# A change to a kernel

A Trainium2 kernel in Tile for eight cores. Each change is traced through the code before it is run; then its result is given, and at the end why.

## The inputs

From the reference program:

~~~python
kernel_name = 'mk_adaln_d1_jaxref_r8_ef8d47'
~~~

The reference program's inputs, by name, type and shape, before any split over the cores:

~~~text
L0_attn_x: bfloat16 [16, 256, 128]
L0_attn_inW_f: bfloat16 [512, 128]
L0_attn_convW_f: bfloat16 [256, 1, 4]
L0_attn_convB_f: bfloat16 [256]
L0_attn_xpW_f: bfloat16 [40, 256]
L0_attn_dtW_f: bfloat16 [256, 8]
L0_attn_dtB_f: bfloat16 [256]
L0_attn_Alog_f: bfloat16 [256, 16]
L0_attn_Dp_f: bfloat16 [256]
L0_attn_outW_f: bfloat16 [128, 256]
L0_attn_inW_b: bfloat16 [512, 128]
L0_attn_convW_b: bfloat16 [256, 1, 4]
L0_attn_convB_b: bfloat16 [256]
L0_attn_xpW_b: bfloat16 [40, 256]
L0_attn_dtW_b: bfloat16 [256, 8]
L0_attn_dtB_b: bfloat16 [256]
L0_attn_Alog_b: bfloat16 [256, 16]
L0_attn_Dp_b: bfloat16 [256]
L0_attn_outW_b: bfloat16 [128, 256]
L0_ffn_router_w: bfloat16 [8, 128]
L0_ffn_w1: bfloat16 [8, 128, 256]
L0_ffn_w2: bfloat16 [8, 256, 128]
L0_c: bfloat16 [16, 128]
L0_wmod: bfloat16 [128, 768]
~~~

## The kernel

This version passes the check below.

~~~python
from concourse import mybir
import concourse.bass as bass
AF = mybir.ActivationFunctionType
ALU = mybir.AluOpType
BF = mybir.dt.bfloat16
F32 = mybir.dt.float32
U32 = mybir.dt.uint32
def input_shard_spec():
    ax = ("core_a", "core_b", "hbm")
    return {"L0_attn_x": (ax, None, None), "L0_c": (ax, None)}
def kernel(tc, ins, outs):
    nc = tc.nc
    I = {k[3:]: v for k, v in ins.items()}
    out = outs[0]
    S = ("f", "b")
    W = lambda name, s: I[f"attn_{name}_{s}"]
    with tc.sbuf_pool(name="const", bufs=1) as cp, \
            tc.sbuf_pool(name="work", bufs=1) as wp, \
            tc.tile_pool(name="scratch", bufs=1, space=bass.MemoryType.DRAM) as dp, \
            tc.tile_pool(name="psum", bufs=2, space=bass.MemoryType.PSUM) as pp:
        def big(name):
            return pp.tile([128, 1024], F32, name=name, tag="big")
        def acc(name):
            return pp.tile([128, 512], F32, name=name, tag="acc")
        def misc(name):
            return pp.tile([128, 512], F32, name=name, tag="misc")
        def k1(shape, dt, name):
            return wp.tile(shape, dt, name=name, tag="k1", bufs=14)
        with tc.manual_schedule():
            body(nc, tc, I, S, W, out, cp, wp, dp, big, acc, misc, k1)
def body(nc, tc, I, S, W, out, cp, wp, dp, big, acc, misc, k1):
    crow = cp.tile([2, 128], BF, name="crow")
    rowsA = cp.tile([4, 128], BF, name="rowsA")
    rowsB = cp.tile([8, 128], BF, name="rowsB")
    x_sb = cp.tile([128, 4, 128], BF, name="x_sb")
    cw = cp.tile([128, 4, 4], BF, name="cw")
    wmod = cp.tile([128, 768], BF, name="wmod")
    al = cp.tile([128, 4, 16], BF, name="al")
    w1 = cp.tile([128, 8, 256], BF, name="w1")
    w2 = cp.tile([128, 16, 128], BF, name="w2")
    rw = cp.tile([8, 128], BF, name="rw")
    inw, xpn, dtn, own = {}, {}, {}, {}
    for s in S:
        inw[s] = k1([128, 4, 128], BF, f"inw_{s}")
        xpn[s] = cp.tile([40, 256], BF, name=f"xpn_{s}")
        dtn[s] = cp.tile([128, 2, 8], BF, name=f"dtn_{s}")
        own[s] = cp.tile([128, 256], BF, name=f"own_{s}")
    def ld_cw(eng, i):
        eng.dma_start(out=cw[:, 2 * i:2 * i + 2, :],
                      in_=W("convW", S[i])[:, :, :].rearrange("(c p) o k -> p c (o k)", p=128))
    def ld_row(eng, t, r, ap):
        eng.dma_start(out=t[r:r + 2, :], in_=ap.rearrange("(c p) -> c p", c=2))
    def ld_inw(s):
        nc.sync.dma_start(out=inw[s][:], in_=W("inW", s)[:, :].rearrange("(c p) d -> p c d", p=128))
    def ld_small(i):
        s = S[i]
        nc.sync.dma_start(out=xpn[s][:], in_=W("xpW", s)[:, :])
        nc.sync.dma_start(out=dtn[s][:], in_=W("dtW", s)[:, :].rearrange("(c p) r -> p c r", p=128))
        nc.sync.dma_start(out=al[:, 2 * i:2 * i + 2, :], in_=W("Alog", s)[:, :].rearrange("(c p) n -> p c n", p=128))
    nc.sync.dma_start(out=x_sb[:].rearrange("p (b j) d -> p b (j d)", b=2),
                      in_=I["attn_x"][:, :, :].rearrange("b (p j) d -> p b (j d)", j=2))
    nc.sync.dma_start(out=crow[:], in_=I["c"][:, :])
    ld_cw(nc.sync, 0)
    ld_inw("f")
    nc.sync.dma_start(out=wmod[:], in_=I["wmod"][:, :])
    ld_small(0)
    ld_inw("b")
    ld_cw(nc.sync, 1)
    ld_small(1)
    for r, (nm, s) in enumerate((("convB", "b"), ("dtB", "b"), ("Dp", "f"), ("Dp", "b"))):
        ld_row(nc.sync, rowsB, 2 * r, W(nm, s)[:])
    for s in S:
        nc.sync.dma_start(out=own[s][:], in_=W("outW", s)[:, :])
    nc.sync.dma_start(out=rw[:], in_=I["ffn_router_w"][:, :])
    ones = cp.tile([128, 128], F32, name="ones")
    nc.vector.memset(ones[:], 1.0)
    ident = cp.tile([128, 128], BF, name="ident")
    identf = cp.tile([128, 128], F32, name="identf")
    for t in (ident, identf):
        nc.gpsimd.affine_select(t[:], ones[:], pattern=[[1, 128]], compare_op=ALU.is_equal,
                                fill=0.0, base=0, channel_multiplier=-1)
    ld_row(nc.gpsimd, rowsA, 0, W("convB", "f")[:])
    ld_row(nc.gpsimd, rowsA, 2, W("dtB", "f")[:])
    warm = cp.tile([128, 512], BF, name="warm")
    nc.vector.memset(warm[:], 0.0)
    hpad = cp.tile([128, 2, 262], BF, name="hpad")
    nc.vector.memset(hpad[:, :, 0:3], 0.0)
    nc.vector.memset(hpad[:, :, 259:262], 0.0)
    nhalf = cp.tile([128, 4], F32, name="nhalf")
    nc.vector.memset(nhalf[:], -0.5)
    xpT, dtT = {}, {}
    for s in S:
        xpT[s] = cp.tile([128, 2, 48], BF, name=f"xpT_{s}")
        dtT[s] = cp.tile([8, 256], BF, name=f"dtT_{s}")
        nc.vector.memset(xpT[s][:, :, 24:32], 0.0)
    pw = big("ps_warm")
    def warmup(n, w=512):
        for _ in range(n):
            nc.tensor.matmul(pw[:, 0:w], lhsT=warm[:, 0:128], rhs=warm[:, 0:w], start=True, stop=True)
    warmup(5)
    diagc = {0: None, 1: None}
    for i in range(2):
        diagc[i] = wp.tile([128, 2, 4, 128], BF, name=f"diagc{i}", tag="k2", bufs=2)
    def mk_diagc(i, cs):
        for c in cs:
            nc.gpsimd.affine_select(diagc[i][:, c, :, :], cw[:, 2 * i + c, :].unsqueeze(2).to_broadcast([128, 4, 128]),
                                    pattern=[[0, 4], [1, 128]], compare_op=ALU.is_equal,
                                    fill=0.0, base=0, channel_multiplier=-1)
    csil = cp.tile([128, 2], F32, name="csil")
    ps = misc("ps_c")
    nc.tensor.matmul(ps[:, 0:2], lhsT=crow[:], rhs=ident[0:2, 0:2], start=True, stop=True)
    nc.scalar.activation(csil[:], ps[:, 0:2], AF.Silu)
    mk_diagc(0, (0,))
    st = wp.tile([128, 4, 6], F32, name="st")
    mv = wp.tile([128, 4, 2], F32, name="mv")
    ve = wp.tile([128, 4], F32, name="ve")
    rstd = wp.tile([128, 4], F32, name="rstd")
    for b in range(2):
        for j in (2 * b, 2 * b + 1):
            nc.vector.bn_stats(st[:, j, :], x_sb[:, j, :])
        for j in (2 * b, 2 * b + 1):
            nc.vector.bn_aggr(mv[:, j, :], st[:, j, :])
        nc.vector.tensor_scalar_add(ve[:, 2 * b:2 * b + 2], mv[:, 2 * b:2 * b + 2, 1], 1e-5)
        nc.gpsimd.tensor_tensor(rstd[:, 2 * b:2 * b + 2], ve[:, 2 * b:2 * b + 2], nhalf[:, 0:2], ALU.pow)
        if b == 0:
            mk_diagc(0, (1,))
    mk_diagc(1, (0, 1))
    cs3 = cp.tile([128, 3, 2], BF, name="cs3")
    cr = wp.tile([128, 2, 2], F32, name="cr")
    nc.vector.tensor_copy(cs3[:, 0, :], csil[:])
    nc.vector.tensor_sub(cr[:, 0, :], csil[:], cs3[:, 0, :])
    nc.vector.tensor_copy(cs3[:, 1, :], cr[:, 0, :])
    nc.vector.tensor_sub(cr[:, 1, :], cr[:, 0, :], cs3[:, 1, :])
    nc.vector.tensor_copy(cs3[:, 2, :], cr[:, 1, :])
    psm = big("ps_mod")
    mod = cp.tile([128, 12], F32, name="mod")
    sc1 = cp.tile([128, 4], F32, name="sc1")
    sa = lambda b: mod[:, b:b + 1]
    sb = lambda b: mod[:, 6 + b:7 + b]
    def mod_mm(js):
        for j in js:
            for k in range(3):
                nc.tensor.matmul(psm[:, 2 * j:2 * j + 2], lhsT=wmod[:, 128 * j:128 * j + 128], rhs=cs3[:, k, :],
                                 start=(k == 0), stop=(k == 2))
    cxw, zw = {}, {}
    for s in S:
        cxw[s] = cp.tile([128, 2, 4, 128], BF, name=f"cxw_{s}")
        zw[s] = cp.tile([128, 256], BF, name=f"zw_{s}")
    def prep_conv(i, c, eng):
        s = S[i]
        ps = acc("ps_cx")
        nc.tensor.matmul(ps[:], lhsT=inw[s][:, c, :], rhs=diagc[i][:, c, :, :].rearrange("p k e -> p (k e)"),
                         start=True, stop=True)
        eng(cxw[s][:, c, :, :].rearrange("p k e -> p (k e)"), ps[:])
    def prep_z(s, eng, pool):
        ps = pool("ps_zw")
        for c in range(2):
            nc.tensor.matmul(ps[:, 128 * c:128 * c + 128], lhsT=inw[s][:, 2 + c, :], rhs=ident[:],
                             start=True, stop=True)
        eng(zw[s][:], ps[:, 0:256])
    def prep_small(i, eng, pool):
        s = S[i]
        ps = pool("ps_xp")
        for c in range(2):
            nc.tensor.matmul(ps[:, 40 * c:40 * c + 40], lhsT=xpn[s][:, 128 * c:128 * c + 128],
                             rhs=ident[0:40, 0:40], start=True, stop=True)
        for c in range(2):
            nc.tensor.matmul(ps[0:8, 128 + 128 * c:256 + 128 * c], lhsT=dtn[s][:, c, :], rhs=ident[:],
                             start=True, stop=True)
        pv = ps[:, 0:80].rearrange("p (c e) -> p c e", c=2)
        eng(xpT[s][:, :, 0:24], pv[:, :, 0:24])
        eng(xpT[s][:, :, 32:48], pv[:, :, 24:40])
        eng(dtT[s][:], ps[0:8, 128:384])
    xh = wp.tile([128, 4, 128], BF, name="xh")
    def ln_x(b):
        for j in range(2):
            q = 2 * b + j
            nc.vector.tensor_scalar(xh[:, q, :], x_sb[:, q, :], mv[:, q, 0:1], rstd[:, q:q + 1],
                                    ALU.subtract, ALU.mult)
    def ln_T(b, ps):
        for j in range(2):
            nc.tensor.matmul(ps[:, 128 * j:128 * j + 128], lhsT=xh[:, 2 * b + j, :], rhs=ident[:], start=True, stop=True)
    def ln_h(b, ps):
        nc.vector.tensor_scalar(hpad[:, b, 3:259].rearrange("p (t j) -> p j t", j=2),
                                ps[:, 0:256].rearrange("p (j t) -> p j t", j=2),
                                sc1[:, b:b + 1], sa(b), ALU.mult, ALU.add)
    vecA = cp.tile([128, 4], F32, name="vecA")
    vecB = cp.tile([128, 8], F32, name="vecB")
    convB = lambda i, c: vecA[:, c:c + 1] if i == 0 else vecB[:, c:c + 1]
    dtB = lambda i, c: vecA[:, 2 + c:3 + c] if i == 0 else vecB[:, 2 + c:3 + c]
    Dp = lambda i, c: vecB[:, 4 + 2 * i + c:5 + 2 * i + c]
    warmup(1)
    prep_conv(0, 0, nc.scalar.copy)
    ln_x(0)
    ps0 = misc("ps_xT")
    ln_T(0, ps0)
    mod_mm((0, 1))
    nc.vector.tensor_scalar_add(sc1[:, 0:2], psm[:, 2:4], 1.0)
    nc.vector.tensor_copy(mod[:, 0:2], psm[:, 0:2])
    ln_h(0, ps0)
    prep_conv(0, 1, nc.scalar.copy)
    ps = acc("ps_rowsA")
    nc.tensor.matmul(ps[:, 0:4], lhsT=rowsA[:], rhs=ident[0:4, 0:4], start=True, stop=True)
    nc.scalar.copy(vecA[:], ps[:, 0:4])
    ln_x(1)
    ps1 = misc("ps_xT")
    ln_T(1, ps1)
    ln_h(1, ps1)
    u, sz, delta, duT, dtt, dB, cbc, ct, Bt = {}, {}, {}, {}, {}, {}, {}, {}, {}
    for s in S:
        for c in range(2):
            u[s, c] = cp.tile([128, 512], BF, name=f"u_{s}{c}")
            delta[s, c] = cp.tile([128, 512], F32, name=f"delta_{s}{c}")
            sz[s, c] = cp.tile([128, 512], BF, name=f"sz_{s}{c}")
        dtt[s] = cp.tile([8, 512], BF, name=f"dtt_{s}")
        ct[s] = cp.tile([48, 512], BF, name=f"ct_{s}")
        Bt[s] = cp.tile([128, 4, 16], BF, name=f"Bt_{s}")
    def bsl(bs):
        return slice(256 * bs[0], 256 * bs[-1] + 256)
    def u_mm(i, c, bs, ps):
        s = S[i]
        for n, b in enumerate(bs):
            for k in range(4):
                o = k if s == "f" else 6 - k
                nc.tensor.matmul(ps[:, 256 * n:256 * n + 256], lhsT=cxw[s][:, c, k, :], rhs=hpad[:, b, o:o + 256],
                                 start=(k == 0), stop=(k == 3))
    def u_silu(i, c, bs, ps):
        nc.scalar.activation(u[S[i], c][:, bsl(bs)], ps[:, 0:256 * len(bs)], AF.Silu, bias=convB(i, c))
    def z_mm(s, c, ps):
        nc.tensor.matmul(ps[:], lhsT=zw[s][:, 128 * c:128 * c + 128], rhs=hpad[:, :, 3:259], start=True, stop=True)
    def z_silu(s, c, ps):
        nc.scalar.activation(sz[s, c][:], ps[:], AF.Silu)
    def dc_mm(s, bs, ps):
        for c in range(2):
            nc.tensor.matmul(ps[0:48, 0:256 * len(bs)], lhsT=xpT[s][:, c, :], rhs=u[s, c][:, bsl(bs)],
                             start=(c == 0), stop=(c == 1))
    def dtt_cp(s, bs, ps, eng):
        eng(dtt[s][:, bsl(bs)], ps[0:8, 0:256 * len(bs)])
    def ct_cp(s, bs, ps):
        nc.vector.tensor_copy(ct[s][32:48, bsl(bs)], ps[32:48, 0:256 * len(bs)])
    def c_bcast(s, b, split):
        cd = dp.tile([16, 256], BF, name=f"cd_{s}{b}")
        nc.sync.dma_start(out=cd[:], in_=ct[s][32:48, 256 * b:256 * b + 256])
        cbc[s, b] = cp.tile([128, 16, 256], BF, name=f"cbc_{s}{b}", tag="cbc", bufs=3)
        n = 16 // split
        for g in range(split):
            nc.sync.dma_start(out=cbc[s, b][:, n * g:n * g + n, :],
                              in_=cd[n * g:n * g + n, :].unsqueeze(0).to_broadcast([128, n, 256]))
    def B_mm(s, bs, ps):
        for b in bs:
            for k in range(2):
                q = 2 * b + k
                for c in range(2):
                    nc.tensor.matmul(ps[:, 16 * q:16 * q + 16], lhsT=u[s, c][:, 128 * q:128 * q + 128],
                                     rhs=xpT[s][:, c, 8:24], start=(c == 0), stop=(c == 1))
    def B_cp(s, bs, ps):
        q = slice(2 * bs[0], 2 * bs[-1] + 2)
        nc.vector.tensor_copy(Bt[s][:, q, :].rearrange("p a n -> p (a n)"), ps[:, 16 * q.start:16 * q.stop])
    def B_diag(s, b, split):
        for k in range(2):
            dB[s, 2 * b + k] = cp.tile([128, 16, 128], BF, name=f"dB_{s}{2 * b + k}", tag="dB", bufs=6)
        n = 16 // split
        for g in range(split):
            for k in range(2):
                nc.gpsimd.affine_select(dB[s, 2 * b + k][:, n * g:n * g + n, :],
                                        Bt[s][:, 2 * b + k, n * g:n * g + n].unsqueeze(2).to_broadcast([128, n, 128]),
                                        pattern=[[0, n], [1, 128]], compare_op=ALU.is_equal,
                                        fill=0.0, base=0, channel_multiplier=-1)
    def dt_mm(s, c, bs, ps):
        nc.tensor.matmul(ps[:, 0:256 * len(bs)], lhsT=dtT[s][:, 128 * c:128 * c + 128], rhs=dtt[s][:, bsl(bs)],
                         start=True, stop=True)
    def sp_act(i, c, bs, ps):
        nc.scalar.activation(delta[S[i], c][:, bsl(bs)], ps[:, 0:256 * len(bs)], AF.Softplus, bias=dtB(i, c))
    def du_mul(s, b):
        r = []
        for c in range(2):
            d = wp.tile([128, 256], BF, name=f"du{c}", tag=f"du{c}", bufs=2)
            nc.vector.tensor_mul(d[:], delta[s, c][:, 256 * b:256 * b + 256], u[s, c][:, 256 * b:256 * b + 256])
            r.append(d)
        return r
    def du_T(s, b, du, eng, ps):
        duT[s, b] = cp.tile([128, 2, 256], BF, name=f"duT_{s}{b}")
        for c in range(2):
            for k in range(2):
                nc.tensor.matmul(ps[:, 256 * k + 128 * c:256 * k + 128 * c + 128],
                                 lhsT=du[c][:, 128 * k:128 * k + 128], rhs=ident[:], start=True, stop=True)
        eng(duT[s, b][:].rearrange("p a d -> p (a d)"), ps[:])
    A = cp.tile([128, 4, 16], F32, name="A")
    def mk_A(i):
        ea = wp.tile([128, 32], F32, name=f"ea{i}")
        nc.scalar.activation(ea[:], al[:, 2 * i:2 * i + 2, :].rearrange("p a n -> p (a n)"), AF.Exp)
        nc.scalar.activation(A[:, 2 * i:2 * i + 2, :].rearrange("p a n -> p (a n)"), ea[:], AF.Copy, scale=-1.0)
    vcopy = nc.vector.tensor_copy
    for b in range(2):
        for c in range(2):
            ps = acc("ps_u")
            u_mm(0, c, (b,), ps)
            u_silu(0, c, (b,), ps)
        if b == 0:
            prep_small(0, vcopy, misc)
            prep_z("f", vcopy, misc)
    psr = misc("ps_rowsB")
    nc.tensor.matmul(psr[:, 0:8], lhsT=rowsB[:], rhs=ident[0:8, 0:8], start=True, stop=True)
    vcopy(vecB[:], psr[:, 0:8])
    psd0 = misc("ps_dc")
    dc_mm("f", (0,), psd0)
    dtt_cp("f", (0,), psd0, vcopy)
    for c in range(2):
        ps = acc("ps_z")
        z_mm("f", c, ps)
        z_silu("f", c, ps)
    psb = misc("ps_B")
    B_mm("f", (0,), psb)
    B_cp("f", (0,), psb)
    B_diag("f", 0, 4)
    ct_cp("f", (0,), psd0)
    c_bcast("f", 0, 4)
    psd1 = misc("ps_dc")
    dc_mm("f", (1,), psd1)
    dtt_cp("f", (1,), psd1, vcopy)
    spd = [acc("ps_dt"), acc("ps_dt")]
    for b in range(2):
        for c in range(2):
            nc.tensor.matmul(spd[c][:, 256 * b:256 * b + 256], lhsT=dtT["f"][:, 128 * c:128 * c + 128],
                             rhs=dtt["f"][:, 256 * b:256 * b + 256], start=True, stop=True)
            nc.scalar.activation(delta["f", c][:, 256 * b:256 * b + 256], spd[c][:, 256 * b:256 * b + 256],
                                 AF.Softplus, bias=dtB(0, c))
    mod_mm((2, 3, 4, 5))
    vcopy(mod[:, 2:12], psm[:, 2:12])
    psb = misc("ps_B")
    B_mm("f", (1,), psb)
    B_cp("f", (1,), psb)
    ct_cp("f", (1,), psd1)
    c_bcast("f", 1, 1)
    nc.sync.dma_start(out=w1[:], in_=I["ffn_w1"][:, :, :].rearrange("e d f -> d e f"))
    nc.sync.dma_start(out=w2[:], in_=I["ffn_w2"][:, :, :].rearrange("e (c p) d -> p (e c) d", p=128))
    mk_A(0)
    psc = big("ps_cxb")
    for c in range(2):
        nc.tensor.matmul(psc[:, 512 * c:512 * c + 512], lhsT=inw["b"][:, c, :],
                         rhs=diagc[1][:, c, :, :].rearrange("p k e -> p (k e)"), start=True, stop=True)
    vcopy(cxw["b"][:, 0, :, :].rearrange("p k e -> p (k e)"), psc[:, 0:512])
    du = du_mul("f", 0)
    du_T("f", 0, du, vcopy, misc("ps_duT"))
    groups = [(i, c, g) for i in range(2) for c in range(2) for g in range(4)]
    SEQ = [(0, 0), (1, 0), (0, 1), (2, 0), (1, 1), (3, 0), (2, 1), (4, 0), (3, 1), (5, 0), (6, 0), (4, 1), (7, 0)]
    SEQ += [(q, 0) for q in range(8, 16)] + [(q, 1) for q in (5, 6, 7)] + [(q, 1) for q in range(8, 16)]
    ON_DVE = {1, 4, 10, 11, 16, 17, 20, 22, 31}
    NOW = {20, 31}
    dA, pbs, hs, hcs, yps, yg = {}, {}, {}, {}, {}, {}
    dgD = cp.tile([128, 4, 128], BF, name="dgD")
    halves = []
    def exps(q, bs, ks=range(4)):
        i, c, g = groups[q]
        s = S[i]
        if (q, bs[0]) not in dA:
            if len(bs) == 2:
                t = wp.tile([128, 2, 4, 256], F32, name="dA", tag="dA", bufs=6)
            else:
                if not halves:
                    p = wp.tile([128, 2, 4, 256], F32, name="dA", tag="dA", bufs=6)
                    halves.extend([p[:, 0:1, :, :], p[:, 1:2, :, :]])
                t = halves.pop(0)
            rc = 0 if s == "f" else 255
            nc.vector.memset(t[:, :, :, rc:rc + 1], 0.0)
            for n, b in enumerate(bs):
                dA[q, b] = t[:, n, :, :]
            dA["t", q, bs[0]] = t
        t = dA["t", q, bs[0]]
        lo = 1 if s == "f" else 0
        src = delta[s, c][:].rearrange("p (b t) -> p b t", b=2)
        for k in ks:
            nc.scalar.activation(t[:, :, k, lo:lo + 255], src[:, bs[0]:bs[-1] + 1, lo:lo + 255], AF.Exp,
                                 scale=A[:, 2 * i + c, 4 * g + k:4 * g + k + 1])
    def dbu(k):
        q, b = SEQ[k]
        i, c, g = groups[q]
        s = S[i]
        pb = big("ps_dbu")
        pbs[k] = pb
        pv = pb[:].rearrange("p (n t) -> p n t", n=4)
        for h in range(2):
            for k_ in range(2):
                nc.tensor.matmul(pv[:, 2 * h:2 * h + 2, 128 * k_:128 * k_ + 128],
                                 lhsT=duT[s, b][:, k_, 128 * c:128 * c + 128],
                                 rhs=dB[s, 2 * b + k_][:, 4 * g + 2 * h:4 * g + 2 * h + 2, :], start=True, stop=True)
    def scan(k):
        q, b = SEQ[k]
        s = S[groups[q][0]]
        pb = pbs[k]
        h_ = wp.tile([128, 1024], BF, name="h_", tag="h_", bufs=3)
        hs[k] = h_
        a_ = dA[q, b].rearrange("p n t -> p (n t)")
        nsp = 4 if k in (0, 13) else 1
        for m in range(nsp):
            sl = slice(1024 // nsp * m, 1024 // nsp * (m + 1))
            if s == "f":
                nc.vector.tensor_tensor_scan(h_[:, sl], a_[:, sl], pb[:, sl], 0.0, ALU.mult, ALU.add)
            else:
                nc.vector.tensor_tensor_scan(h_[:, sl][:, ::-1], a_[:, sl][:, ::-1], pb[:, sl][:, ::-1], 0.0,
                                             ALU.mult, ALU.add)
    def hc(k):
        q, b = SEQ[k]
        i, c, g = groups[q]
        hcs[k] = wp.tile([128, 1024], BF, name="hc", tag="hc", bufs=4)
        eng = nc.vector if k in ON_DVE else nc.gpsimd
        eng.tensor_mul(hcs[k][:], hs[k][:], cbc[S[i], b][:, 4 * g:4 * g + 4, :].rearrange("p n t -> p (n t)"))
    def ysum(k):
        q, b = SEQ[k]
        i, c, g = groups[q]
        if g == 0:
            yps[b] = acc("ps_y")
            nc.tensor.matmul(yps[b][:, 0:256], lhsT=dgD[:, 2 * i + c, :], rhs=u[S[i], c][:, 256 * b:256 * b + 256],
                             start=True, stop=False)
        nc.tensor.matmul(yps[b][:, 0:256], lhsT=ident[:], rhs=warm[:, 0:256], start=False, stop=False)
        for m in range(4):
            nc.tensor.matmul(yps[b][:, 0:256], lhsT=ident[:], rhs=hcs[k][:, 256 * m:256 * m + 256],
                             start=False, stop=(g == 3 and m == 3))
    def ygate(k):
        q, b = SEQ[k]
        i, c, g = groups[q]
        if g == 3:
            yg[b, i, c] = wp.tile([128, 256], BF, name=f"yg{b}{i}{c}")
            nc.vector.tensor_mul(yg[b, i, c][:], yps[b][:, 0:256], sz[S[i], c][:, 256 * b:256 * b + 256])
    exps(0, (0,))
    exps(1, (0,))
    dbu(0)
    B_diag("f", 1, 1)
    nc.gpsimd.affine_select(dgD[:], vecB[:, 4:8].unsqueeze(2).to_broadcast([128, 4, 128]),
                            pattern=[[0, 4], [1, 128]], compare_op=ALU.is_equal,
                            fill=0.0, base=0, channel_multiplier=-1)
    exps(0, (1,))
    exps(2, (0, 1))
    gates = cp.tile([128, 4], F32, name="gates")
    hga = cp.tile([128, 2], F32, name="hga")
    dga = cp.tile([128, 2, 128], BF, name="dga")
    owT = cp.tile([128, 2, 2, 2, 128], BF, name="owT")
    gbb = cp.tile([128, 2, 128], F32, name="gbb")
    rT = cp.tile([128, 8], F32, name="rT")
    iota8 = cp.tile([128, 8], F32, name="iota8")
    def bg_gates():
        P = nc.gpsimd
        P.tensor_scalar(sc1[:, 2:4], mod[:, 8:10], 1.0, None, ALU.add)
        gt = wp.tile([128, 3, 4], F32, name="gt")
        for i, col in enumerate((4, 10)):
            g = mod[:, col:col + 2]
            sl = slice(2 * i, 2 * i + 2)
            P.tensor_scalar(gt[:, 0, sl], g, 0.0, 2.0, ALU.is_ge, ALU.mult)
            P.tensor_scalar(gt[:, 0, sl], gt[:, 0, sl], -1.0, None, ALU.add)
            P.tensor_tensor(gt[:, 1, sl], g, gt[:, 0, sl], ALU.mult)
            P.tensor_scalar(gt[:, 1, sl], gt[:, 1, sl], 0.25, None, ALU.max)
            P.tensor_tensor(gates[:, sl], gt[:, 1, sl], gt[:, 0, sl], ALU.mult)
        P.tensor_scalar(hga[:], gates[:, 0:2], 0.5, None, ALU.mult)
        P.affine_select(dga[:], hga[:].unsqueeze(2).to_broadcast([128, 2, 128]),
                        pattern=[[0, 2], [1, 128]], compare_op=ALU.is_equal,
                        fill=0.0, base=0, channel_multiplier=-1)
        P.iota(iota8[:], pattern=[[1, 8]], base=0, channel_multiplier=0, allow_small_or_imprecise_dtypes=True)
    def bg_ow(i):
        ps = misc("ps_ow")
        for c in range(2):
            nc.tensor.matmul(ps[:, 256 * c:256 * c + 256], lhsT=own[S[i]][:, 128 * c:128 * c + 128],
                             rhs=dga[:].rearrange("p b o -> p (b o)"), start=True, stop=True)
        nc.scalar.copy(owT[:, :, i, :, :].rearrange("p b c o -> p c b o"),
                       ps[:].rearrange("p (c b o) -> p c b o", c=2, b=2))
    def bg_gb():
        dg = wp.tile([128, 2, 128], F32, name="dg")
        for b in range(2):
            nc.scalar.activation(dg[:, b, :], identf[:], AF.Copy, scale=gates[:, 2 + b:3 + b])
        ps = misc("ps_gb")
        nc.tensor.matmul(ps[:, 0:256], lhsT=ones[:], rhs=dg[:].rearrange("p b o -> p (b o)"), start=True, stop=True)
        nc.tensor.matmul(ps[:, 256:264], lhsT=rw[:], rhs=ident[0:8, 0:8], start=True, stop=True)
        nc.scalar.copy(gbb[:].rearrange("p b o -> p (b o)"), ps[:, 0:256])
        nc.scalar.copy(rT[:], ps[:, 256:264])
    T = {0: {}, 1: {}}
    def t_x1(b):
        t = T[b]
        ps = misc("ps_o")
        for j in range(2):
            n = 0
            for i in range(2):
                for c in range(2):
                    nc.tensor.matmul(ps[:, 128 * j:128 * j + 128],
                                     lhsT=yg[b, i, c][:].rearrange("p (t j) -> p j t", j=2)[:, j, :],
                                     rhs=owT[:, b, i, c, :], start=(n == 0), stop=(n == 3))
                    n += 1
        x1 = t["x1"] = k1([128, 2, 128], F32, f"x1_{b}")
        st2 = wp.tile([128, 2, 6], F32, name=f"st2_{b}")
        mv2 = wp.tile([128, 2, 2], F32, name=f"mv2_{b}")
        ve2 = wp.tile([128, 2], F32, name=f"ve2_{b}")
        rs2 = wp.tile([128, 2], F32, name=f"rs2_{b}")
        nc.vector.tensor_add(x1[:].rearrange("p j d -> p (j d)"), ps[:, 0:256],
                             x_sb[:, 2 * b:2 * b + 2, :].rearrange("p j d -> p (j d)"))
        for j in range(2):
            nc.vector.bn_stats(st2[:, j, :], x1[:, j, :])
        for j in range(2):
            nc.vector.bn_aggr(mv2[:, j, :], st2[:, j, :])
        nc.vector.tensor_scalar_add(ve2[:], mv2[:, :, 1], 1e-5)
        nc.gpsimd.tensor_tensor(rs2[:], ve2[:], nhalf[:, 0:2], ALU.pow)
        t["mv2"], t["rs2"] = mv2, rs2
        if b == 0:
            t_xh2(b)
    def t_xh2(b):
        t = T[b]
        xh2 = t["xh2"] = k1([128, 2, 128], F32, f"xh2_{b}")
        for j in range(2):
            (nc.gpsimd if b == 0 else nc.vector).tensor_scalar(
                xh2[:, j, :], t["x1"][:, j, :], t["mv2"][:, j, 0:1], t["rs2"][:, j:j + 1], ALU.subtract, ALU.mult)
    def t_h2(b):
        t = T[b]
        ps = [misc("ps_hT"), misc("ps_hT")]
        for j in range(2):
            nc.tensor.transpose(ps[j][:, 0:128], t["xh2"][:, j, :], identf[:])
        h2f = t["h2f"] = k1([128, 256], F32, f"h2f_{b}")
        h2 = t["h2"] = wp.tile([128, 256], BF, name=f"h2_{b}")
        def h2a(o, j):
            nc.scalar.activation(o[:, 128 * j:128 * j + 128], ps[j][:, 0:128], AF.Identity,
                                 scale=sc1[:, 2 + b:3 + b], bias=sb(b))
        def h2v(o, j):
            nc.vector.tensor_scalar(o[:, 128 * j:128 * j + 128], ps[j][:, 0:128], sc1[:, 2 + b:3 + b], sb(b),
                                    ALU.mult, ALU.add)
        if b == 0:
            for o in (h2, h2f):
                for j in range(2):
                    h2a(o, j)
        else:
            h2v(h2, 0)
            h2a(h2, 1)
            h2a(h2f, 0)
            h2v(h2f, 1)
        t["gl"] = {}
        t["oe"] = wp.tile([128, 4, 2, 2, 128], BF, name=f"oe_{b}", tag="oe", bufs=1)
    def t_router(b):
        t = T[b]
        ps = misc("ps_r")
        for j in range(2):
            nc.tensor.matmul(ps[:, 8 * j:8 * j + 8], lhsT=t["h2f"][:, 128 * j:128 * j + 128], rhs=rT[:],
                             start=True, stop=True)
        lg = t["lg"] = wp.tile([128, 2, 8], F32, name=f"lg_{b}")
        (nc.scalar.copy if b == 0 else vcopy)(lg[:].rearrange("p j e -> p (j e)"), ps[:, 0:16])
    def t_e1(b, e):
        t = T[b]
        ps = (misc, acc)[e % 2 if b == 1 else 0]("ps_e1")
        for c in range(2):
            nc.tensor.matmul(ps[:, 256 * c:256 * c + 256], lhsT=w1[:, e, 128 * c:128 * c + 128], rhs=t["h2"][:],
                             start=True, stop=True)
        gl = t["gl"][e] = k1([128, 2, 256], BF, "gl")
        nc.scalar.activation(gl[:].rearrange("p c t -> p (c t)"), ps[:], AF.Gelu)
    def t_top(b):
        t = T[b]
        lg = t["lg"]
        mx = wp.tile([128, 2, 8], F32, name=f"mx_{b}")
        ix = wp.tile([128, 2, 8], U32, name=f"ix_{b}")
        ixf = t["ixf"] = wp.tile([128, 2, 2], F32, name=f"ixf_{b}")
        dd = wp.tile([128, 2], F32, name=f"dd_{b}")
        th = t["th"] = wp.tile([128, 2], F32, name=f"th_{b}")
        for j in range(2):
            nc.vector.max(mx[:, j, :], lg[:, j, :])
        nc.vector.tensor_sub(dd[:], mx[:, :, 0], mx[:, :, 1])
        nc.scalar.activation(th[:], dd[:], AF.Tanh, scale=0.5)
        for j in range(2):
            nc.vector.max_index(ix[:, j, :], mx[:, j, :], lg[:, j, :])
        nc.vector.tensor_copy(ixf[:], ix[:, :, 0:2])
    def t_we(b):
        t = T[b]
        ww = wp.tile([128, 2, 2], F32, name=f"ww_{b}")
        nc.vector.tensor_scalar(ww[:, 0, :], t["th"][:], 0.5, 0.5, ALU.mult, ALU.add)
        nc.vector.tensor_scalar(ww[:, 1, :], t["th"][:], -0.5, 0.5, ALU.mult, ALU.add)
        wf = wp.tile([128, 2, 2, 8], F32, name=f"wf_{b}")
        for j in range(2):
            for k in range(2):
                nc.vector.tensor_scalar(wf[:, k, j, :], iota8[:], t["ixf"][:, j, k:k + 1], ww[:, k, j:j + 1],
                                        ALU.is_equal, ALU.mult)
        we = t["we"] = wp.tile([128, 2, 8], F32, name=f"we_{b}")
        nc.vector.tensor_add(we[:], wf[:, 0, :, :], wf[:, 1, :, :])
    def t_e2(b, p):
        t = T[b]
        ps = misc("ps_e2") if b == 0 else big("ps_e2")
        for j in range(2):
            for e in (2 * p, 2 * p + 1):
                o = 256 * j + 128 * (e % 2)
                for c in range(2):
                    nc.tensor.matmul(ps[:, o:o + 128], lhsT=t["gl"][e][:, c, 128 * j:128 * j + 128],
                                     rhs=w2[:, 2 * e + c, :], start=(c == 0), stop=(c == 1))
        if b == 0:
            for j in range(2):
                for e in range(2):
                    nc.scalar.activation(t["oe"][:, p, j, e, :], ps[:, 256 * j + 128 * e:256 * j + 128 * e + 128],
                                         AF.Copy, scale=t["we"][:, j, 2 * p + e:2 * p + e + 1])
        else:
            nc.vector.tensor_mul(t["oe"][:, p, :, :, :],
                                 ps[:, 0:512].rearrange("p (j e d) -> p j e d", j=2, e=2),
                                 t["we"][:, :, 2 * p:2 * p + 2].unsqueeze(3).to_broadcast([128, 2, 2, 128]))
    def t_sum(b, p):
        t = T[b]
        if p == 0:
            t["ps_f"] = (misc if b == 0 else acc)("ps_f")
        for e in range(2):
            nc.tensor.matmul(t["ps_f"][:, 0:256], lhsT=ident[:], rhs=t["oe"][:, p, :, e, :],
                             start=(p == 0 and e == 0), stop=(p == 3 and e == 1))
    def t_out(b):
        t = T[b]
        ft = k1([128, 2, 128], F32, f"ft_{b}")
        nc.vector.tensor_mul(ft[:], t["ps_f"][:, 0:256].rearrange("p (j d) -> p j d", j=2),
                             gbb[:, b, :].unsqueeze(1).to_broadcast([128, 2, 128]))
        mine = wp.tile([128, 256], BF, name=f"mine_{b}")
        nc.vector.tensor_add(mine[:], ft[:].rearrange("p j d -> p (j d)"), t["x1"][:].rearrange("p j d -> p (j d)"))
        every = wp.tile([128, 8, 256], BF, name=f"every{b}")
        with tc.collective(replica_groups=[list(range(8))], shared_outs=[every[:]], sems=1) as cc:
            (recv,) = cc.sems
            cc.remote_dma_broadcast_einops(every[:], mine[:], remote_sem=recv, repeat="R p f -> S p R f")
            cc.wait_inc(recv, 16, acquire=[every[:]])
        nc.sync.dma_start(out=out[:, :, :].rearrange("(r b) (p j) d -> b p r (j d)", b=2, j=2)[b], in_=every[:])
    keep = {}
    tailE = [(q, (0,)) for q in range(9, 16)] + [(q, (1,)) for q in (5, 6, 7)] + [(q, (1,)) for q in range(8, 16)]
    def nextE():
        exps(*tailE.pop(0))
    def slot_pe(k):
        if k == 0:
            vcopy(cxw["b"][:, 1, :, :].rearrange("p k e -> p (k e)"), psc[:, 512:1024])
            exps(1, (1,))
            d = du_mul("f", 1)
            du_T("f", 1, d, vcopy, misc("ps_duT"))
        elif k == 1:
            exps(3, (0, 1))
        elif k == 2:
            exps(4, (0, 1))
            prep_z("b", nc.scalar.copy, misc)
            prep_small(1, nc.scalar.copy, misc)
        elif k == 3:
            mk_A(1)
        elif k == 4:
            exps(5, (0,))
            keep["u0"] = misc("ps_u")
            u_mm(1, 0, (0, 1), keep["u0"])
        elif k == 5:
            keep["u1"] = misc("ps_u")
            u_mm(1, 1, (0, 1), keep["u1"])
        elif k == 7:
            for c in range(2):
                u_silu(1, c, (0, 1), keep[f"u{c}"])
            for c in range(2):
                ps = misc("ps_z")
                z_mm("b", c, ps)
                z_silu("b", c, ps)
            exps(6, (0,))
        elif k == 9:
            keep["dc"] = misc("ps_dc")
            dc_mm("b", (0, 1), keep["dc"])
            dtt_cp("b", (0, 1), keep["dc"], nc.scalar.copy)
            psb = misc("ps_B")
            B_mm("b", (0, 1), psb)
            B_cp("b", (0, 1), psb)
            ct_cp("b", (0, 1), keep["dc"])
            c_bcast("b", 0, 1)
            exps(7, (0,))
            B_diag("b", 0, 1)
        elif k == 10:
            for c in range(2):
                ps = misc("ps_dt")
                dt_mm("b", c, (0, 1), ps)
                sp_act(1, c, (0, 1), ps)
        elif k == 11:
            keep["du"] = du_mul("b", 0)
            exps(8, (0,), range(0, 2))
        elif k == 12:
            nextE(), nextE(), nextE(), nextE()
        elif k == 14:
            keep["du"] = du_mul("b", 1)
        elif k == 15:
            du_T("b", 1, keep["du"], nc.scalar.copy, misc("ps_duT"))
            B_diag("b", 1, 1)
            c_bcast("b", 1, 1)
        elif k == 16:
            bg_ow(0)
        elif k == 17:
            bg_ow(1)
        elif k == 18:
            bg_gb()
        elif k == 22:
            t_x1(0)
        elif k == 25:
            t_h2(0)
        elif k == 26:
            t_router(0)
        elif k == 27:
            for e in range(2):
                t_e1(0, e)
            t_top(0)
            for e in range(2, 4):
                t_e1(0, e)
        elif k == 28:
            t_we(0)
            for e in range(4, 8):
                t_e1(0, e)
        elif k == 29:
            t_e2(0, 0)
            t_e2(0, 1)
        elif k == 30:
            t_e2(0, 2)
            t_e2(0, 3)
        if 13 <= k <= 26 and tailE:
            nextE()
    last = len(SEQ) - 1
    for k in range(len(SEQ)):
        if k < last and k != 12:
            dbu(k + 1)
        if k >= 2 and k - 2 not in NOW:
            ysum(k - 2)
        if k - 1 in NOW:
            ysum(k - 1)
        if k == 12:
            du_T("b", 0, keep["du"], nc.scalar.copy, misc("ps_duT"))
            exps(8, (0,), range(2, 4))
            dbu(13)
        scan(k)
        if k in NOW or k not in ON_DVE:
            hc(k)
        if k >= 1 and k - 1 in ON_DVE and k - 1 not in NOW:
            hc(k - 1)
        for m in (k - 2, k - 1):
            if m >= 0 and ((m in NOW) == (m == k - 1)):
                ygate(m)
        if k == 3:
            bg_gates()
        slot_pe(k)
    ysum(last - 1)
    ysum(last)
    ygate(last)
    t_x1(1)
    for p in range(4):
        t_sum(0, p)
    t_out(0)
    t_xh2(1)
    t_h2(1)
    t_e1(1, 0)
    t_router(1)
    t_e1(1, 1)
    t_top(1)
    for e in range(2, 8):
        t_e1(1, e)
    t_we(1)
    t_e2(1, 0)
    t_e2(1, 1)
    t_sum(1, 0)
    t_e2(1, 2)
    t_sum(1, 1)
    t_e2(1, 3)
    t_sum(1, 2)
    t_sum(1, 3)
    t_out(1)
~~~

## The check

Each version is built for the chip and then run in the instruction-level simulator with its race detector on. The run must end, and the outputs must be finite and agree with the reference within bounds. A version can fail by a data race, a semaphore race, a deadlock, NaN or inf, wrong values, a read of memory that it has not written, or a refusal by the build. The simulator fills memory that was never written with NaN and refuses most reads of bytes that still belong to an earlier tile. Tile gives a tile its slot at its first write; tiles of one tag take their slots in the order in which the code first writes them, while other ready work may be reordered; a deadlock over slots is found when the kernel is built.

## Change 1, to the kernel above

~~~diff
--- before.py
+++ after.py
@@ -94,6 +94,7 @@
         dtT[s] = cp.tile([8, 256], BF, name=f"dtT_{s}")
         nc.vector.memset(xpT[s][:, :, 24:32], 0.0)
     pw = big("ps_warm")
+    psm = pw[:, 512:536]
     def warmup(n, w=512):
         for _ in range(n):
             nc.tensor.matmul(pw[:, 0:w], lhsT=warm[:, 0:128], rhs=warm[:, 0:w], start=True, stop=True)
@@ -110,29 +111,46 @@
     ps = misc("ps_c")
     nc.tensor.matmul(ps[:, 0:2], lhsT=crow[:], rhs=ident[0:2, 0:2], start=True, stop=True)
     nc.scalar.activation(csil[:], ps[:, 0:2], AF.Silu)
+    cwf = cp.tile([128, 4], F32, name="cwf")
     mk_diagc(0, (0,))
+    for k in range(4):
+        nc.scalar.activation(diagc[0][:, 1, k, :], ident[:], AF.Copy, scale=cwf[:, k:k + 1])
     st = wp.tile([128, 4, 6], F32, name="st")
     mv = wp.tile([128, 4, 2], F32, name="mv")
     ve = wp.tile([128, 4], F32, name="ve")
     rstd = wp.tile([128, 4], F32, name="rstd")
-    for b in range(2):
-        for j in (2 * b, 2 * b + 1):
-            nc.vector.bn_stats(st[:, j, :], x_sb[:, j, :])
-        for j in (2 * b, 2 * b + 1):
-            nc.vector.bn_aggr(mv[:, j, :], st[:, j, :])
-        nc.vector.tensor_scalar_add(ve[:, 2 * b:2 * b + 2], mv[:, 2 * b:2 * b + 2, 1], 1e-5)
-        nc.gpsimd.tensor_tensor(rstd[:, 2 * b:2 * b + 2], ve[:, 2 * b:2 * b + 2], nhalf[:, 0:2], ALU.pow)
-        if b == 0:
-            mk_diagc(0, (1,))
-    mk_diagc(1, (0, 1))
     cs3 = cp.tile([128, 3, 2], BF, name="cs3")
     cr = wp.tile([128, 2, 2], F32, name="cr")
+    xh = wp.tile([128, 4, 128], BF, name="xh")
+    def stat(j):
+        nc.vector.bn_stats(st[:, j, :], x_sb[:, j, :])
+    def aggr(j):
+        nc.vector.bn_aggr(mv[:, j, :], st[:, j, :])
+    def rstd_b(b):
+        sl = slice(2 * b, 2 * b + 2)
+        nc.vector.tensor_scalar_add(ve[:, sl], mv[:, sl, 1], 1e-5)
+        nc.gpsimd.tensor_tensor(rstd[:, sl], ve[:, sl], nhalf[:, 0:2], ALU.pow)
+    def ln_x(q):
+        nc.vector.tensor_scalar(xh[:, q, :], x_sb[:, q, :], mv[:, q, 0:1], rstd[:, q:q + 1], ALU.subtract, ALU.mult)
+    stat(0)
+    stat(1)
+    aggr(0)
+    nc.vector.tensor_copy(cwf[:], cw[:, 1, :])
+    aggr(1)
     nc.vector.tensor_copy(cs3[:, 0, :], csil[:])
+    rstd_b(0)
     nc.vector.tensor_sub(cr[:, 0, :], csil[:], cs3[:, 0, :])
+    stat(2)
     nc.vector.tensor_copy(cs3[:, 1, :], cr[:, 0, :])
+    stat(3)
     nc.vector.tensor_sub(cr[:, 1, :], cr[:, 0, :], cs3[:, 1, :])
+    aggr(2)
     nc.vector.tensor_copy(cs3[:, 2, :], cr[:, 1, :])
-    psm = big("ps_mod")
+    ln_x(0)
+    ln_x(1)
+    aggr(3)
+    rstd_b(1)
+    mk_diagc(1, (0, 1))
     mod = cp.tile([128, 12], F32, name="mod")
     sc1 = cp.tile([128, 4], F32, name="sc1")
     sa = lambda b: mod[:, b:b + 1]
@@ -171,12 +189,6 @@
         eng(xpT[s][:, :, 0:24], pv[:, :, 0:24])
         eng(xpT[s][:, :, 32:48], pv[:, :, 24:40])
         eng(dtT[s][:], ps[0:8, 128:384])
-    xh = wp.tile([128, 4, 128], BF, name="xh")
-    def ln_x(b):
-        for j in range(2):
-            q = 2 * b + j
-            nc.vector.tensor_scalar(xh[:, q, :], x_sb[:, q, :], mv[:, q, 0:1], rstd[:, q:q + 1],
-                                    ALU.subtract, ALU.mult)
     def ln_T(b, ps):
         for j in range(2):
             nc.tensor.matmul(ps[:, 128 * j:128 * j + 128], lhsT=xh[:, 2 * b + j, :], rhs=ident[:], start=True, stop=True)
@@ -189,23 +201,22 @@
     convB = lambda i, c: vecA[:, c:c + 1] if i == 0 else vecB[:, c:c + 1]
     dtB = lambda i, c: vecA[:, 2 + c:3 + c] if i == 0 else vecB[:, 2 + c:3 + c]
     Dp = lambda i, c: vecB[:, 4 + 2 * i + c:5 + 2 * i + c]
+    warmup(2)
+    prep_conv(0, 0, nc.scalar.copy)
     warmup(1)
-    prep_conv(0, 0, nc.scalar.copy)
-    ln_x(0)
+    mod_mm((0, 1))
     ps0 = misc("ps_xT")
     ln_T(0, ps0)
-    mod_mm((0, 1))
     nc.vector.tensor_scalar_add(sc1[:, 0:2], psm[:, 2:4], 1.0)
     nc.vector.tensor_copy(mod[:, 0:2], psm[:, 0:2])
     ln_h(0, ps0)
     prep_conv(0, 1, nc.scalar.copy)
-    ps = acc("ps_rowsA")
-    nc.tensor.matmul(ps[:, 0:4], lhsT=rowsA[:], rhs=ident[0:4, 0:4], start=True, stop=True)
-    nc.scalar.copy(vecA[:], ps[:, 0:4])
-    ln_x(1)
-    ps1 = misc("ps_xT")
-    ln_T(1, ps1)
-    ln_h(1, ps1)
+    psr = misc("ps_rowsA")
+    nc.tensor.matmul(psr[:, 0:4], lhsT=rowsA[:], rhs=ident[0:4, 0:4], start=True, stop=True)
+    nc.scalar.copy(vecA[:], psr[:, 0:4])
+    warmup(1, 256)
+    ln_x(2)
+    ln_x(3)
     u, sz, delta, duT, dtt, dB, cbc, ct, Bt = {}, {}, {}, {}, {}, {}, {}, {}, {}
     for s in S:
         for c in range(2):
@@ -291,14 +302,20 @@
         nc.scalar.activation(ea[:], al[:, 2 * i:2 * i + 2, :].rearrange("p a n -> p (a n)"), AF.Exp)
         nc.scalar.activation(A[:, 2 * i:2 * i + 2, :].rearrange("p a n -> p (a n)"), ea[:], AF.Copy, scale=-1.0)
     vcopy = nc.vector.tensor_copy
-    for b in range(2):
-        for c in range(2):
-            ps = acc("ps_u")
-            u_mm(0, c, (b,), ps)
-            u_silu(0, c, (b,), ps)
-        if b == 0:
-            prep_small(0, vcopy, misc)
-            prep_z("f", vcopy, misc)
+    psu = big("ps_u")
+    for c in range(2):
+        u_mm(0, c, (0,), psu[:, 512 * c:512 * c + 512])
+        u_silu(0, c, (0,), psu[:, 512 * c:512 * c + 512])
+        if c == 0:
+            ps1 = misc("ps_xT")
+            ln_T(1, ps1)
+            ln_h(1, ps1)
+    prep_small(0, vcopy, misc)
+    prep_z("f", vcopy, misc)
+    for c in range(2):
+        ps = acc("ps_u")
+        u_mm(0, c, (1,), ps)
+        u_silu(0, c, (1,), ps)
     psr = misc("ps_rowsB")
     nc.tensor.matmul(psr[:, 0:8], lhsT=rowsB[:], rhs=ident[0:8, 0:8], start=True, stop=True)
     vcopy(vecB[:], psr[:, 0:8])
@@ -315,6 +332,10 @@
     B_diag("f", 0, 4)
     ct_cp("f", (0,), psd0)
     c_bcast("f", 0, 4)
+    psc = big("ps_cxb")
+    for c in range(2):
+        nc.tensor.matmul(psc[:, 512 * c:512 * c + 512], lhsT=inw["b"][:, c, :],
+                         rhs=diagc[1][:, c, :, :].rearrange("p k e -> p (k e)"), start=True, stop=True)
     psd1 = misc("ps_dc")
     dc_mm("f", (1,), psd1)
     dtt_cp("f", (1,), psd1, vcopy)
@@ -327,6 +348,8 @@
                                  AF.Softplus, bias=dtB(0, c))
     mod_mm((2, 3, 4, 5))
     vcopy(mod[:, 2:12], psm[:, 2:12])
+    for c in range(2):
+        vcopy(cxw["b"][:, c, :, :].rearrange("p k e -> p (k e)"), psc[:, 512 * c:512 * c + 512])
     psb = misc("ps_B")
     B_mm("f", (1,), psb)
     B_cp("f", (1,), psb)
@@ -335,17 +358,14 @@
     nc.sync.dma_start(out=w1[:], in_=I["ffn_w1"][:, :, :].rearrange("e d f -> d e f"))
     nc.sync.dma_start(out=w2[:], in_=I["ffn_w2"][:, :, :].rearrange("e (c p) d -> p (e c) d", p=128))
     mk_A(0)
-    psc = big("ps_cxb")
-    for c in range(2):
-        nc.tensor.matmul(psc[:, 512 * c:512 * c + 512], lhsT=inw["b"][:, c, :],
-                         rhs=diagc[1][:, c, :, :].rearrange("p k e -> p (k e)"), start=True, stop=True)
-    vcopy(cxw["b"][:, 0, :, :].rearrange("p k e -> p (k e)"), psc[:, 0:512])
+    warmup(3)
     du = du_mul("f", 0)
     du_T("f", 0, du, vcopy, misc("ps_duT"))
+    du = du_mul("f", 1)
     groups = [(i, c, g) for i in range(2) for c in range(2) for g in range(4)]
     SEQ = [(0, 0), (1, 0), (0, 1), (2, 0), (1, 1), (3, 0), (2, 1), (4, 0), (3, 1), (5, 0), (6, 0), (4, 1), (7, 0)]
     SEQ += [(q, 0) for q in range(8, 16)] + [(q, 1) for q in (5, 6, 7)] + [(q, 1) for q in range(8, 16)]
-    ON_DVE = {1, 4, 10, 11, 16, 17, 20, 22, 31}
+    ON_DVE = {1, 10, 16, 20, 31}
     NOW = {20, 31}
     dA, pbs, hs, hcs, yps, yg = {}, {}, {}, {}, {}, {}
     dgD = cp.tile([128, 4, 128], BF, name="dgD")
@@ -472,24 +492,21 @@
         nc.scalar.copy(gbb[:].rearrange("p b o -> p (b o)"), ps[:, 0:256])
         nc.scalar.copy(rT[:], ps[:, 256:264])
     T = {0: {}, 1: {}}
-    def t_x1(b):
-        t = T[b]
-        ps = misc("ps_o")
-        for j in range(2):
-            n = 0
-            for i in range(2):
-                for c in range(2):
-                    nc.tensor.matmul(ps[:, 128 * j:128 * j + 128],
-                                     lhsT=yg[b, i, c][:].rearrange("p (t j) -> p j t", j=2)[:, j, :],
-                                     rhs=owT[:, b, i, c, :], start=(n == 0), stop=(n == 3))
-                    n += 1
+    units = [(i, c) for i in range(2) for c in range(2)]
+    def t_o(b, units, ps):
+        for j in range(2):
+            for i, c in units:
+                nc.tensor.matmul(ps[j][:, 0:128], lhsT=yg[b, i, c][:].rearrange("p (t j) -> p j t", j=2)[:, j, :],
+                                 rhs=owT[:, b, i, c, :], start=((i, c) == (0, 0)), stop=((i, c) == (1, 1)))
+    def t_x1(b, ps):
+        t = T[b]
         x1 = t["x1"] = k1([128, 2, 128], F32, f"x1_{b}")
         st2 = wp.tile([128, 2, 6], F32, name=f"st2_{b}")
         mv2 = wp.tile([128, 2, 2], F32, name=f"mv2_{b}")
         ve2 = wp.tile([128, 2], F32, name=f"ve2_{b}")
         rs2 = wp.tile([128, 2], F32, name=f"rs2_{b}")
-        nc.vector.tensor_add(x1[:].rearrange("p j d -> p (j d)"), ps[:, 0:256],
-                             x_sb[:, 2 * b:2 * b + 2, :].rearrange("p j d -> p (j d)"))
+        for j in range(2):
+            nc.vector.tensor_add(x1[:, j, :], ps[j][:, 0:128], x_sb[:, 2 * b + j, :])
         for j in range(2):
             nc.vector.bn_stats(st2[:, j, :], x1[:, j, :])
         for j in range(2):
@@ -597,6 +614,10 @@
         for e in range(2):
             nc.tensor.matmul(t["ps_f"][:, 0:256], lhsT=ident[:], rhs=t["oe"][:, p, :, e, :],
                              start=(p == 0 and e == 0), stop=(p == 3 and e == 1))
+    def tail_warm():
+        pz = big("ps_warm")
+        for _ in range(6):
+            nc.tensor.matmul(pz[:, 0:512], lhsT=warm[:, 0:128], rhs=warm[:], start=True, stop=True)
     def t_out(b):
         t = T[b]
         ft = k1([128, 2, 128], F32, f"ft_{b}")
@@ -616,10 +637,9 @@
         exps(*tailE.pop(0))
     def slot_pe(k):
         if k == 0:
-            vcopy(cxw["b"][:, 1, :, :].rearrange("p k e -> p (k e)"), psc[:, 512:1024])
             exps(1, (1,))
-            d = du_mul("f", 1)
-            du_T("f", 1, d, vcopy, misc("ps_duT"))
+            du_T("f", 1, du, vcopy, misc("ps_duT"))
+            bg_gates()
         elif k == 1:
             exps(3, (0, 1))
         elif k == 2:
@@ -635,7 +655,7 @@
         elif k == 5:
             keep["u1"] = misc("ps_u")
             u_mm(1, 1, (0, 1), keep["u1"])
-        elif k == 7:
+        elif k == 6:
             for c in range(2):
                 u_silu(1, c, (0, 1), keep[f"u{c}"])
             for c in range(2):
@@ -643,13 +663,14 @@
                 z_mm("b", c, ps)
                 z_silu("b", c, ps)
             exps(6, (0,))
-        elif k == 9:
+        elif k == 8:
             keep["dc"] = misc("ps_dc")
             dc_mm("b", (0, 1), keep["dc"])
             dtt_cp("b", (0, 1), keep["dc"], nc.scalar.copy)
-            psb = misc("ps_B")
-            B_mm("b", (0, 1), psb)
-            B_cp("b", (0, 1), psb)
+            keep["B"] = misc("ps_B")
+            B_mm("b", (0, 1), keep["B"])
+        elif k == 9:
+            B_cp("b", (0, 1), keep["B"])
             ct_cp("b", (0, 1), keep["dc"])
             c_bcast("b", 0, 1)
             exps(7, (0,))
@@ -677,28 +698,36 @@
         elif k == 18:
             bg_gb()
         elif k == 22:
-            t_x1(0)
+            pso = [misc("ps_o"), misc("ps_o")]
+            t_o(0, units, pso)
+            t_x1(0, pso)
+        elif k == 24:
+            t_h2(0)
         elif k == 25:
-            t_h2(0)
+            t_router(0)
         elif k == 26:
-            t_router(0)
+            t_top(0)
+            t_e1(0, 0)
+            t_e1(0, 1)
         elif k == 27:
-            for e in range(2):
-                t_e1(0, e)
-            t_top(0)
-            for e in range(2, 4):
-                t_e1(0, e)
+            t_we(0)
+            t_e1(0, 2)
+            t_e1(0, 3)
         elif k == 28:
-            t_we(0)
-            for e in range(4, 8):
-                t_e1(0, e)
+            t_e1(0, 4)
+            t_e1(0, 5)
         elif k == 29:
+            t_e1(0, 6)
+            t_e1(0, 7)
+        elif k == 30:
             t_e2(0, 0)
             t_e2(0, 1)
-        elif k == 30:
+        elif k == 31:
             t_e2(0, 2)
             t_e2(0, 3)
-        if 13 <= k <= 26 and tailE:
+        if 13 <= k and tailE and k != 26:
+            nextE()
+        if 17 <= k <= 20:
             nextE()
     last = len(SEQ) - 1
     for k in range(len(SEQ)):
@@ -720,16 +749,18 @@
         for m in (k - 2, k - 1):
             if m >= 0 and ((m in NOW) == (m == k - 1)):
                 ygate(m)
-        if k == 3:
-            bg_gates()
         slot_pe(k)
+    pso = [misc("ps_o"), misc("ps_o")]
+    t_o(1, units[:3], pso)
     ysum(last - 1)
     ysum(last)
     ygate(last)
-    t_x1(1)
+    t_o(1, units[3:], pso)
+    t_x1(1, pso)
     for p in range(4):
         t_sum(0, p)
     t_out(0)
+    tail_warm()
     t_xh2(1)
     t_h2(1)
     t_e1(1, 0)
~~~

### Trace

**Step 1. Hunks in order.**
- `psm = pw[:, 512:536]` puts the modulation sums in the second bank of tag `big`'s first tile.
- `cwf` is a new [128, 4] F32 tile in `cp`. Four ScalarE activations now write `diagc[0][:, 1, k, :]`, and the statistics are interleaved with the `cs3` chain.
- `ln_x` moves up and takes one `q`. The warmups, `mod_mm((0, 1))` and `ps_rowsA` (now tag `misc`) are reordered.
- `psu = big("ps_u")` is new. `ps1` moves between the two `u_mm` calls.
- `psc` moves up; both its copies follow the `mod` copy.
- `warmup(3)` follows `mk_A(0)`, and `du_mul("f", 1)` leaves slot 0.
- `ON_DVE` shrinks. `t_x1` splits into `t_o` and `t_x1`, with two `misc` tiles. `tail_warm` is added.
- The `slot_pe` cases shift, and `exps` run ahead faster.

**Step 2. `psm` inside `pw`.** A [128, 1024] F32 tile is 4 KiB per partition, which is two 2 KiB banks. Columns 512 to 535 lie in the second bank. `warmup` writes at most `pw[:, 0:512]`, the first bank. Could a warmup's `start=True` clear accumulation bits under `mod_mm`? The Trainium skill's page on PSUM says the zero region is only the bank that holds the output, so it cannot. Within `mod_mm`, each `j` finishes its three matmuls before the next `j` starts, and its columns 2j and 2j+1 are disjoint from the others. This closes.

**Step 3. The new `cwf`.** Who writes it before its first read? In printed order:
1. `cwf = cp.tile([128, 4], F32, name="cwf")`, which names the tile and writes nothing.
2. `mk_diagc(0, (0,))`, which reads `cw` and writes `diagc[0][:, 0, ...]`.
3. `for k in range(4): nc.scalar.activation(diagc[0][:, 1, k, :], ident[:], AF.Copy, scale=cwf[:, k:k + 1])`.
4. `stat(0)`, `stat(1)`, `aggr(0)`.
5. `nc.vector.tensor_copy(cwf[:], cw[:, 1, :])`.

The trips k = 0, 1, 2 and 3 read `cwf[:, 0:1]`, `cwf[:, 1:2]`, `cwf[:, 2:3]` and `cwf[:, 3:4]`. Every one is traced before the only write. No other line in the kernel assigns `cwf`.

**Step 4. Can the dependency machinery turn this around?** Reads and writes are tracked from the access history as instructions are traced. When the activation is recorded, the history of `cwf` is empty, so it gets no read-after-write wait. The later `tensor_copy` sees four earlier readers, so it gets a write-after-read edge and must run after them. Could ScalarE simply be late, so that the VectorE copy lands first? That edge forbids it, so the order is fixed the wrong way round. The slot also comes at the first write, so at these four reads the tile has no written bytes at all. Either the reading is refused as unwritten, or NaN is read as the scale of `ident`. Both are the same fault: a read of memory never written.

**Step 5. What depends on those bytes.** `prep_conv(0, 1, nc.scalar.copy)` multiplies by `diagc[0][:, 1, :, :]`, and its result feeds `cxw["f"][:, 1]` and then every `u["f", 1]`. The bad values would thus reach the outputs. The old line `mk_diagc(0, (1,))`, which read the loaded `cw` directly, has been removed, so nothing else fills this half.

**Step 6. Tag `big`, two slots.** First writes come in the order `pw`, `psu`, `psc`, then `ps_dbu`. `pw` is still used by `mod_mm((2, 3, 4, 5))` and by `warmup(3)` after `psc` is written. Does `psc` wait for `pw`? Slots are allocated from a free pool, and `psu` ends with `u_silu(0, 1, (0,), ...)`, before `psc`. `psc` can take that slot. `dbu(0)` then takes whichever of `pw` and `psc` is done; both end before it. No cycle appears.

**Step 7. The `ln` order.** `ln_x(0)` and `ln_x(1)` follow `rstd_b(0)`. `ln_x(2)` and `ln_x(3)` follow `rstd_b(1)`. `ln_T(1, ps1)` follows both, and `u_mm(0, c, (1,), ps)` follows `ln_h(1, ps1)`. `convB(0, c)` reads `vecA`, filled earlier by `nc.scalar.copy(vecA[:], psr[:, 0:4])`. All are written before being read.

**Step 8. `exps` running ahead.** `nc.vector.memset` on a fresh `dA` tile sits on VectorE together with the scans that free slots, and the tag has 6. After k = 12 four of the 18 entries of `tailE` are gone. Slots 13 to 16 take four, 17 to 20 take eight, so 16 are gone at k = 20, up to (13, 1). Pairs still live there are (15,0)/(5,1), (6,1)/(7,1), (8,1)/(9,1), (10,1)/(11,1) and (12,1)/(13,1): five. k = 21 takes (14,1) into a sixth tile, and k = 22 fills its other half with (15,1). Six fit.

**Step 9. The tail.** `len(SEQ)` is 13 + 8 + 3 + 8 = 32, so k = 31 exists and `t_e2(0, 2)` and `t_e2(0, 3)` do run before `t_sum(0, p)`. `pso` takes both `misc` slots after those tiles are drained, and `t_x1(1, pso)` frees them before `ps_f`. The two accumulations sit in separate tiles, so the split `t_o(1, units[:3], pso)` and `t_o(1, units[3:], pso)` keeps its bits. By then `yg[1, 1, 0]` has been written. `keep["dc"]` and `keep["B"]` hold both `misc` slots from k = 8 to k = 9 with no third request before `B_cp` and `ct_cp`. `du` in slot 0 is the `du_mul("f", 1)` result from the enclosing scope.

**Step 10. Weighing.** The places in steps 2 and 6 to 9 close. The read in step 3 is certain on every schedule and is met early, before any matmul on `diagc[0]`. Whether it surfaces at the build or in the simulator is not printed, but its nature is a read before the first write. The forecast is that the version fails when ScalarE takes `cwf[:, 0:1]` as its scale.

Verdict before the run: it reads memory that it has not written, or goes out of bounds (chance of passing: 4 in 100).

### Result

The version read memory that it had not written, or went out of bounds.

~~~text
concourse.bass_interp.WorkerFailure: Worker process crashed during simulation: 1 (exit code 1), 2 (exit code 1), 3 (exit code 1), 4 (exit code 1), 5 (exit code 1), 6 (exit code 1), 7 (exit code 1), 8 (exit code 1)
Worker 1 raised RuntimeError: Attempt to read data for sbuf tensor cwf_178 (id: 37) accessed memory that's uninitialized
(The other workers' errors are in this exception's `raised`, and on stderr.)
~~~

## Trying a fix

Step 3 found this fault: the message's `cwf_178` is the tile `cwf`, read as `scale=cwf[:, k:k + 1]` by code placed ahead of its only write. The four activations have to follow `nc.vector.tensor_copy(cwf[:], cw[:, 1, :])`; moving them keeps the interleaved VectorE order of the change.

~~~diff
--- before.py
+++ after.py
@@ -114,6 +114,4 @@
     cwf = cp.tile([128, 4], F32, name="cwf")
     mk_diagc(0, (0,))
-    for k in range(4):
-        nc.scalar.activation(diagc[0][:, 1, k, :], ident[:], AF.Copy, scale=cwf[:, k:k + 1])
     st = wp.tile([128, 4, 6], F32, name="st")
     mv = wp.tile([128, 4, 2], F32, name="mv")
@@ -137,4 +135,6 @@
     aggr(0)
     nc.vector.tensor_copy(cwf[:], cw[:, 1, :])
+    for k in range(4):
+        nc.scalar.activation(diagc[0][:, 1, k, :], ident[:], AF.Copy, scale=cwf[:, k:k + 1])
     aggr(1)
     nc.vector.tensor_copy(cs3[:, 0, :], csil[:])
~~~

The activations now gain a read-after-write wait on the copy and still precede `prep_conv(0, 1, nc.scalar.copy)`. No tile or instruction is added, and ScalarE has no other work between the two places. The early crash may have hidden a later fault; a recount finds six `dA` tiles enough and no cycle, so a pass is likely. Chance of passing: 88 in 100.

The patched version passed the check.

The run confirms the order: with the loop traced after the copy, each activation waits for `cwf`, and no second fault shows in the check; the patched version was not run on a chip. This cures the fault and adds only the order that the data needs. Nothing of the change is given up. Moving the copy above the loop would also serve, but would put it ahead of `stat(0)` on VectorE.

## Why change 1 failed

Tile takes dependencies from the order in which instructions are traced, so a read recorded first has no write to wait for. Before the change, `mk_diagc(0, (1,))` built this half straight from the loaded `cw`, with no staging tile.

A chip would be harmed too (not run): ScalarE would take leftover SBUF bytes as its per-partition scale, a [128,1] pointer operand by the Trainium skill's ScalarE page.

The trace in hindsight. Steps 3 and 4 decided it, and both hold.

Step 8 overcounts. It says "k = 21 takes (14,1) into a sixth tile", but `scan(21)` handles (5, 1) and is traced before `slot_pe(21)`, so the pair (15,0)/(5,1) is already used up. Four older pairs and the new one make five live tiles; its conclusion that six slots suffice stands.

The result settles where the fault surfaces, which step 10 left open: in the simulator, after the build had accepted the program. The patched version passes with the code of steps 2, 6, 7, 8 and 9 unchanged, which agrees with their closures for the check.

To carry over. When a change adds or reorders accesses to a tile under Tile, find for each read the write that fills the bytes it takes, and check that this write is traced first; a read traced before it gets no wait for it, and the write is ordered behind the read.
